# A change to a kernel

A Trainium2 kernel in raw Bass. Each change is traced through the code before it is run; then its result is given, and at the end why.

## The kernel

This version passes the check below. Parts that the changes do not touch are left out, as marked.

~~~python
import concourse.bass as bass
from concourse import mybir
from contextlib import ExitStack
def preln_gin_then_gcn(nc, x, src, dst, src_tiles, dst_tiles, features_of, epsilon, We, be, W1, b1, g1, beta1,
                       W2, b2, g2, beta2, Wl, bl, out):
    f32, f16, i32 = mybir.dt.float32, mybir.dt.float16, mybir.dt.int32
    ALU = mybir.AluOpType
    ACT = mybir.ActivationFunctionType
    N, D = x.shape
    E, DE = src.shape[0], We.shape[0]
    P = 128
    J = 4
    GE = P * J
    NG = 2 * -(-E // (2 * GE))
    NTILE = NG * J
    LIVE = -(-E // P)
    NL = LIVE // J
    G1, G2 = 5, 8
    SPARE_ROWS = 2 * G1
    GFULL = E // GE
    TFULL = E // P
    TREST = E - TFULL * P
    C = 8
    BN = P * C
    NB = -(-N // BN)
    TAIL = N - BN
    SEEN = ((NB - 1) * BN - TAIL) // C
    CN = 2 * C
    NBIG = -(-N // (P * CN))
    SEEN_BIG = (NBIG * P * CN - N) // CN
    BANK = 512
    PAD = N + SPARE_ROWS * P
    ROWS, W = out.shape
    EPS = 1e-5
    RB = 8
    RW = 1 << RB
    CW = 2 * -(-(PAD + 1) // (2 * RW))
    QW = 512
# ... lines 39 to 49 left out
    R, RH = 3, 2
# ... lines 51 to 54 left out
    table = out.rearrange("n w -> (n w)")[0:ROWS * D].rearrange("(n d) -> n d", d=D)
    beyond = out.rearrange("n w -> (n w)")[ROWS * D:ROWS * W].rearrange("(p f) -> p f", p=P)
    dis_tab = nc.dram_tensor("inv_sqrt_degree", (CW * RW, 1), f32, kind="Internal").ap()
    y1_s = nc.dram_tensor("y1_feature_major", (NB, P, BN), f32, kind="Internal").ap()
    def wait(eng, sem, value):
        if not (isinstance(value, int) and value <= 0):
            eng.wait_ge(sem, value)
# ... lines 62 to 76 left out
    def node_rows(t, k, lo=0):
        base = TAIL if tail(k) else BN * k
# ... lines 79 to 83 left out
    def flat(t):
        return t[:, :, :].rearrange("p a f -> p (a f)")
    ctx = ExitStack()
    with ctx:
        def sem(name):
            return ctx.enter_context(nc.semaphore(name))
        def sems(name, n):
            return [sem(f"{name}{m}") for m in range(n)]
        def spilt_sems(name):
            return {u: sem(f"{name}{u}") for u in SPILT}
        def sb(name, shape, dt=f32, scope=ctx):
            return scope.enter_context(nc.sbuf_tensor(name, shape, dt))
        def ring(name, n, shape, dt=f32, scope=ctx):
            return [sb(f"{name}{m}", shape, dt, scope) for m in range(n)]
        ident = sb("ident", [P, P])
        ORDER = 7
        order = sb("order", [P, ORDER * P])
        onward = order[:, 0:(ORDER - 1) * P]
        upto = order[:, P:ORDER * P]
        trash = sb("trash", [P, SPARE_ROWS])
        src_i = sb("src_i", [P, NG, J], i32)
        dst_i = sb("dst_i", [P, NG, J], i32)
        src_k = sb("src_k", [P, NG, J])
        dst_k = sb("dst_k", [P, NG, J])
        norm = sb("norm", [P, NG, J])
        w1 = sb("w1", [D, D])
        w2 = sb("w2", [D, D])
        wlT = sb("wlT", [D, D])
        blB = sb("blB", [P, D])
        gain = sb("gain", [P, CN + J])
        sign = sb("sign", [P, 2])
        lneps = sb("lneps", [P, 1])
        cols = sb("cols", [P, 7])
# ... lines 117 to 122 left out
        FREE = max(3 * HALVES * QW, NKEPT * BN - NG * J * D)
        spare = big[:, 0:FREE]
        iota_f = spare[:, FREE - QW // 2:FREE].bitcast(f16)
        number = spare[:, FREE - QW // 2 - 1:FREE - QW // 2]
        ends = spare[:, FREE - QW // 2 - 1 - NB:FREE - QW // 2 - 1]
# ... lines 128 to 131 left out
        psum = [ctx.enter_context(nc.psum_tensor(f"psum{n}", [P, 2 * BANK], f32)) for n in range(4)]
        pool_go = sem("pool_go"); dve_go = sem("dve_go"); a_iota = sem("a_iota")
        top_max = sem("top_max"); top_turned = sem("top_turned"); top_row = sem("top_row")
        s_kin = sems("s_kin", 2); s_pad = sem("s_pad"); s_same = sem("s_same"); s_gap = sem("s_gap"); s_hop = sem("s_hop"); s_dest = sem("s_dest")
        s_tot = sem("s_tot"); s_pay = sem("s_pay"); s_sent = sems("s_sent", 2); s_landed = sem("s_landed")
# ... lines 137 to 141 left out
        NS = NTILE // G1
# ... lines 143 to 149 left out
        def scatter(pool, g):
            def add(t):
                pool.indirect_dma_start(
                    out=table[:, :], out_offset=bass.IndirectOffsetOnAxis(ap=dest[:, t:t + 1], axis=0),
                    in_=flat(msgs)[:, t * D:(t + 1) * D], in_offset=None, compute_op=ALU.add).then_inc(s_sent[g % 2], 16)
# ... lines 155 to 158 left out
            if others:
                if g > 2:
                    pool.wait_ge(before, pool.value_load(hold[0:1, g - 1:g], min_val=16 * G1, max_val=16 * G1 * NS))
# ... lines 162 to 170 left out
        def pairs(same, j, lo, hi):
            base = j * (j + 1) // 2
# ... lines 173 to 177 left out
        def start_places(dve):
            dve.tensor_tensor(gap[:, :].rearrange("p (g j) -> p g j", j=SPARE_ROWS),
                              trash[:, :].rearrange("p (a j) -> p a j", a=1).broadcast_to((P, NTILE // SPARE_ROWS, SPARE_ROWS)),
                              flat(dst_k)[:, 0:NTILE].rearrange("p (g j) -> p g j", j=SPARE_ROWS), ALU.subtract).then_inc(s_gap, 1)
            dve.wait_ge(s_gap, 1)
        def compare(dve, g, same, keyT):
            dve.wait_ge(s_kin[g % 2], 16 * (g // 2 + 1))
            wait(dve, s_tot, g - len(same) + 1)
            if g == LASTS:
                dve.memset(keyT[g % 2][:, E - g * G1 * P:len(members(g)) * P], PAD).then_inc(s_pad, 1)
                dve.wait_ge(s_pad, 1)
            for j in members(g):
                t = g * G1 + j
                dve.scalar_tensor_tensor(out=pairs(same[g % len(same)], j, 0, j + 1), in0=keyT[g % 2][:, 0:(j + 1) * P],
                                         scalar=flat(dst_k)[:, t:t + 1], in1=upto[:, (ORDER - 2 - j) * P:(ORDER - 1) * P],
                                         op0=ALU.is_equal, op1=ALU.mult, accum_out=seen[:, t:t + 1]).then_inc(s_same, 1)
        def place(dve, g):
            dve.wait_ge(s_same, compared(g))
            dve.scalar_tensor_tensor(out=tiles(hop, g), in0=tiles(seen, g), scalar=1.0, in1=tiles(gap, g),
                                     op0=ALU.not_equal, op1=ALU.mult).then_inc(s_hop, 1)
            dve.wait_ge(s_hop, g + 1)
            dve.tensor_tensor(tiles(dest, g), tiles(hop, g), tiles(flat(dst_k), g), ALU.add).then_inc(s_dest, 1)
        def sums(pe, g, same, tot, depth):
# ... lines 201 to 203 left out
            for o in range(n):
                for j in range(o, n):
                    t = g * G1 + j
                    m = nc.tensor.matmul(tot[:, o * D:(o + 1) * D], pairs(same[g % len(same)], j, o, o + 1),
                                         flat(msgs)[:, t * D:(t + 1) * D], start=(j == o), stop=(j == n - 1))
            m.then_inc(s_tot, 1)
        def keep(act, g, tot):
            act.wait_ge(s_tot, g + 1)
            n = len(members(g))
            act.activation(flat(msgs)[:, g * G1 * D:(g * G1 + n) * D], tot[:, 0:n * D], ACT.Copy,
                           scale=sign[:, 0:1]).then_inc(s_pay, 1)
        with ExitStack() as edge_scope:
            WeB = sb("WeB", [P, J * D], f32, edge_scope)
# ... lines 217 to 223 stand in the diff
            in_ring = [t[:, :] for t in ring("n_x", XR // 2, [P, wide], f32, edge_scope)]
            LAST = [(NBIG - XR // 2 + n) % XR for n in range(XR // 2)]
            xb = [t.rearrange("p (c d) -> p c d", c=CN) for t in
                  [aside[LAST.index(u)] if u in LAST else in_ring.pop() for u in range(XR)]]
            n_xin = [sems(f"n_xin{h}_", XR) for h in range(2)]
            def big_rows(t, k, lo=0):
                base = N - P * CN if isinstance(k, int) and k == NBIG - 1 else P * CN * k
                return t[bass.ds(base + lo * CN, (P - lo) * CN), :].rearrange("(p c) d -> p (c d)", c=CN)
# ... lines 232 to 332 stand in the diff
            g_ea = sems("g_ea", 2); g_xs = sems("g_xs", 2); g_h = sem("g_h"); g_msg = sem("g_msg")
            g_ef = sem("g_ef"); g_er = sem("g_er")
            def layer_norm_and_messages(scope):
                EP = 3
                st = ring("n_st_", RN, [P, COLS, 6], f32, scope)
                means = ring("n_means", RN, [P, COLS], f32, scope); apart = sb("n_apart", [P, COLS], f32, scope)
                within = sb("n_within", [P, COLS], f32, scope); between = sb("n_between", [P, COLS], f32, scope)
                var = ring("n_var", RN, [P, COLS], f32, scope); sd = ring("n_sd_", RN, [P, COLS], f32, scope)
                iv = ring("n_iv_", RN, [P, COLS], f32, scope)
                rs = ring("n_rs_", RN, [P, COLS], f32, scope); nm = ring("n_nm_", RN, [P, COLS], f32, scope)
                hs = sb("g_hs", [P, J, D], f32, scope)
                CH = 4
                eaT = ring("g_eaT", 2, [J * DE, CH * P], f32, scope)
                ef = ring("g_ef_", 2, [P, J, D], f32, scope)
                ef_p = [psum[v][:, BANK:2 * BANK] for v in range(EP)]
                same_e = ring("e_same", 2, [P, PAIRS * P], f32, scope); keyT_e = [sb("e_key", [P, G1 * P], i32, scope), spare[:, 3 * wide:3 * wide + G1 * P].bitcast(i32)]
                top = sb("e_top", [P, NS], f32, scope); peak = sb("e_peak", [NS, 1], f32, scope)
                low = sb("e_low", [P, NS], f32, scope); bottom = sb("e_bottom", [NS, 1], f32, scope)
                row = ring("e_row_", 2, [1, EARLY], i32, scope); need_0 = sb("need_0", [1, EARLY], i32, scope)
                meets = sb("e_meets", [1, NS], f32, scope)
                def has_block(k):
                    return 0 <= k < NBIG
                def from_col(k):
                    return 0 if has_block(k) else CN
                def edges_of(k):
                    return msgs[:, k, :].rearrange("p (j d) -> p j d", j=J)
                def early_at(k):
                    g, rest = divmod(k - FIRST_AT, SPACING)
                    return g if rest == 0 and 0 <= g < PLACED else None
                def sync_program(sp):
                    def load(k):
                        if k >= RN:
                            store(k - RN)
# ... lines 366 to 374 stand in the diff
                        g = early_at(k + 2)
                        if g is not None:
                            wait(sp, s_same, G1 * (g - 1))
                            sp.dma_start(keyT_e[g % 2][:, :], dst[G1 * P * g:G1 * P * (g + 1)].rearrange(
                                "(a e) -> a e", a=1).broadcast_to((P, G1 * P))).then_inc(s_kin[g % 2], 16)
                    def edge_features(g):
                        c = g // CH
                        if g % CH == 0:
                            wait(sp, g_ef, CH * (c - 1))
                            n = min(CH, NL - g) * P
                            sp.dma_start(eaT[c % 2][:, 0:n], features_of[:, g * P:g * P + n]).then_inc(g_ea[c % 2], 16)
                    def store(k):
# ... lines 387 to 393 stand in the diff
                    sp.wait_ge(s_pay, PLACED)
                    sp.wait_ge(g_msg, NL)
                    for k in range(NBIG - XR, NBIG - XR // 2):
# ... lines 397 to 403 stand in the diff
                            pool.indirect_dma_start(
# ... lines 405 to 410 stand in the diff
                        scatter(pool, g)
                def vector_program(dve):
                    def stats(k):
                        u = k % RN
                        wait(dve, n_nm, k - RN + 1)
                        if has_block(k):
                            for c in range(CN):
                                if c % C == 0:
                                    dve.wait_ge(n_xin[c // C][k % XR], 16 * (k // XR + 1))
                                dve.bn_stats(st[u][:, c, :], xb[k % XR][:, c, :]).then_inc(n_st, 1)
                        dve.wait_ge(g_xs[k % 2], 16 * J * (k // 2 + 1))
                        for j in range(J):
                            dve.bn_stats(st[u][:, CN + j, :], edges_of(k)[:, j, :]).then_inc(n_st, 1)
                    def chains(k, m):
                        if k is not None:
                            u, lo = k % RN, from_col(k)
                            even, odd = st[u][:, lo:COLS, 0:3], st[u][:, lo:COLS, 3:6]
                            dve.wait_ge(n_st, COLS * k + COLS - lo)
                            dve.tensor_tensor(apart[:, lo:COLS], even[:, :, 1], odd[:, :, 1], ALU.subtract).then_inc(n_ap, 1)
# ... lines 430 to 433 left out
                        if k is not None:
                            dve.wait_ge(n_ap, k + 1)
                            dve.scalar_tensor_tensor(out=between[:, lo:COLS], in0=apart[:, lo:COLS], scalar=D / 4, in1=apart[:, lo:COLS],
                                                     op0=ALU.mult, op1=ALU.mult).then_inc(n_ch, 1)
                            dve.tensor_tensor(within[:, lo:COLS], even[:, :, 2], odd[:, :, 2], ALU.add).then_inc(n_ch, 1)
                        if m is not None:
                            dve.wait_ge(n_iv, m + 1)
                            dve.tensor_tensor(rs[v][:, at:COLS], gain[:, at:COLS], iv[v][:, at:COLS], ALU.mult).then_inc(n_rs, 1)
                        if k is not None:
                            dve.tensor_tensor(means[u][:, lo:COLS], even[:, :, 1], odd[:, :, 1], ALU.add).then_inc(n_mn, 1)
                            dve.wait_ge(n_ch, 2 * (k + 1))
                            dve.tensor_tensor(var[u][:, lo:COLS], between[:, lo:COLS], within[:, lo:COLS], ALU.add).then_inc(n_mv, 1)
                        if m is not None:
                            dve.wait_ge(n_rs, m + 1)
                            dve.wait_ge(n_mn, m + 1)
                            dve.scalar_tensor_tensor(out=nm[v][:, at:COLS], in0=means[v][:, at:COLS], scalar=-0.5, in1=rs[v][:, at:COLS],
                                                     op0=ALU.mult, op1=ALU.mult).then_inc(n_nm, 1)
                    def messages(g):
# ... lines 452 to 454 left out
                        for j in range(J):
                            m = dve.tensor_scalar(hs[:, j, :], edges_of(g)[:, j, :], rs[u][:, CN + j:CN + j + 1], nm[u][:, CN + j:CN + j + 1],
                                                  ALU.mult, ALU.add)
# ... lines 458 to 460 left out
                        dve.scalar_tensor_tensor(out=msgs[:, g, :], in0=flat(hs), scalar=0.0, in1=flat(ef[g % 2]),
                                                 op0=ALU.max, op1=ALU.add).then_inc(g_msg, 1)
                    def blocks_needed(step):
                        if step == 0:
                            dve.tensor_reduce(top[:, :], first_tiles(NS), mybir.AxisListType.X, ALU.max).then_inc(top_max, 1)
                            dve.tensor_reduce(low[:, :], first_tiles(NS)[:, :, 1:G1], mybir.AxisListType.X, ALU.min).then_inc(top_max, 1)
                        if step == 1:
                            dve.wait_ge(top_turned, 1)
                            dve.tensor_reduce(peak[:, :], psum[3][0:NS, 0:P], mybir.AxisListType.X, ALU.max).then_inc(top_max, 1)
                            dve.tensor_reduce(bottom[:, :], psum[3][0:NS, P:2 * P], mybir.AxisListType.X, ALU.min).then_inc(top_max, 1)
                        if step == 2:
                            dve.wait_ge(top_turned, 2)
                            dve.tensor_copy(row[0][:, :], psum[3][0:1, BANK:BANK + EARLY]).then_inc(top_row, 1)
                            dve.tensor_copy(meets[:, :], psum[3][0:1, BANK + NS:BANK + 2 * NS]).then_inc(top_row, 1)
                            dve.wait_ge(top_row, 2)
                            dve.tensor_tensor(meets[:, 0:NS - 1], psum[3][0:1, BANK:BANK + NS - 1], meets[:, 1:NS], ALU.is_ge).then_inc(top_row, 1)
                            dve.tensor_scalar(row[1][:, :], row[0][:, :], (P * CN).bit_length() - 1, None, ALU.logical_shift_right).then_inc(top_row, 1)
                            dve.wait_ge(top_row, 4)
# ... lines 479 to 496 stand in the diff
                            compare(dve, g, same_e, keyT_e)
                            place(dve, g)
                def scalar_program(act):
                    def root(k):
                        u, lo = k % RN, from_col(k)
                        act.wait_ge(n_mv, k + 1)
                        act.activation(sd[u][:, lo:COLS], var[u][:, lo:COLS], ACT.Sqrt, bias=lneps[:, 0:1], scale=1.0 / D).then_inc(n_sd, 1)
                    def apply(k):
                        u = k % RN
                        act.wait_ge(n_nm, k + 1)
                        for c in range(CN):
                            a = act.activation(xb[k % XR][:, c, :], xb[k % XR][:, c, :], ACT.Relu, bias=nm[u][:, c:c + 1],
                                               scale=rs[u][:, c:c + 1])
                            if c % C == C - 1:
                                a.then_inc(n_h, 1)
                    def features(g):
# ... lines 513 to 524 stand in the diff
                            root(k + 2)
                        g = early_at(k - 2)
                        if g is not None:
                            keep(act, g, psum[3])
                def tensor_program(pe):
                    def features(g):
                        c = g // CH
                        pe.wait_ge(g_ea[c % 2], 16 * (c // 2 + 1))
# ... lines 533 to 545 stand in the diff
                        g = early_at(k - 2)
                        if g is not None:
                            if g == 0:
                                pe.wait_ge(top_row, 3)
                            sums(pe, g, same_e, psum[3], 1)
                return sync_program, gpsimd_program, vector_program, scalar_program, tensor_program
            ln_sp, ln_pool, ln_dve, ln_act, ln_pe = layer_norm_and_messages(edge_scope)
        def stat_slices(k, y):
# ... lines 554 to 560 left out
        bn_chain = sem("bn_chain"); bn_root = sem("bn_root")
        def batch_norm(dve, n):
            mvt, tmp = bn_mv[n], bn_tmp[n]
            b, g, beta = (cols[:, 3 * n + m:3 * n + m + 1] for m in range(3))
# ... lines 565 to 567 left out
            link(dve.bn_aggr(mvt[:, 0:2], flat(stat)), 1)
            dve.wait_ge(bn_root, n + 1)
            link(dve.reciprocal(tmp[:, 1:2], tmp[:, 0:1]), 2)
            link(dve.tensor_tensor(bn_s[:, n:n + 1], g, tmp[:, 1:2], ALU.mult), 3)
            link(dve.tensor_tensor(tmp[:, 2:3], mvt[:, 0:1], b, ALU.add), 4)
            link(dve.tensor_tensor(tmp[:, 3:4], b, tmp[:, 2:3], ALU.subtract), 5)
            link(dve.scalar_tensor_tensor(out=bn_t[:, n:n + 1], in0=tmp[:, 3:4], scalar=bn_s[:, n:n + 1], in1=beta,
                                          op0=ALU.mult, op1=ALU.add), 6)
        def bn_square_root(act, n):
            mvt, tmp = bn_mv[n], bn_tmp[n]
            act.wait_ge(bn_chain, 6 * n + 1)
            act.activation(tmp[:, 0:1], mvt[:, 1:2], ACT.Sqrt, bias=lneps[:, 0:1]).then_inc(bn_root, 1)
# ... lines 580 to 583 left out
        d_got = sem("d_got"); dis_ready = sem("dis_ready")
        def gather_degrees(pool, lo, hi):
            for t in range(lo, hi):
                pool.indirect_dma_start(
                    out=flat(norm)[:, t:t + 1], out_offset=None, in_=dis_tab[:, :],
                    in_offset=bass.IndirectOffsetOnAxis(ap=flat(src_i)[:, t:t + 1], axis=0)).then_inc(d_got, 16)
# ... lines 590 to 596 left out
        y1_in = spilt_sems("y1_in"); p3_xin = sems("p3_xin", B); columns = sem("columns")
        def load_y1(sp, sem, i, u):
            sp.dma_start(ys[SPILT.index(u)][:, :], spilled(y1_s, B * i + u)).then_inc(sem[u], 16)
# ... lines 600 to 613 left out
        w_min = sem("w_min"); w_turned = sem("w_turned"); w_step = sem("w_step")
        a_hot = sem("a_hot"); a_step = sem("a_step"); a_used = sem("a_used"); a_deg = sem("a_deg"); a_rt = sem("a_rt")
        a_dis = sem("a_dis"); a_half = sem("a_half"); a_clear = sem("a_clear"); a_turned = sem("a_turned"); a_out = sem("a_out"); a_copied = sem("a_copied")
        p1_in = sems("p1_in", B); p1_tp = sem("p1_tp"); p1_hT = sem("p1_hT"); p1_y = sem("p1_y"); p1_bn = sem("p1_bn")
        p1_ev = sem("p1_ev"); p1_out = spilt_sems("p1_out")
        def scatter_and_first_pass(scope):
# ... lines 620 to 624 left out
            def scratch(n, dt=f32, home="rows"):
                lo = used[home]
# ... lines 627 to 639 left out
            inv, root = zb
# ... lines 641 to 656 left out
            def sync_program(sp):
# ... lines 658 to 663 left out
                for g in range(PLACED + 2, NS):
                    if g == PLACED + 3:
                        for k in range(NBIG - XR // 2, NBIG):
                            sp.wait_ge(n_out[k % XR], 16 * (k // XR + 1))
# ... lines 668 to 670 left out
                    sp.dma_start(keyT[g % 2][:, 0:n], dst[G1 * P * g:G1 * P * g + n].rearrange(
                        "(a e) -> a e", a=1).broadcast_to((P, n))).then_inc(s_kin[g % 2], 16)
                for u in range(XR):
                    sp.wait_ge(n_out[u], 16 * ((NBIG - u + XR - 1) // XR))
                sp.wait_ge(a_turned, 1)
                sp.wait_ge(w_step, 4)
                def store(k):
# ... lines 678 to 681 left out
                    sp.dma_start(spilled(y1_s, k), ys[SPILT.index(u)][:, :]).then_inc(p1_out[u], 16)
                for k in range(NB):
# ... lines 684 to 688 left out
                    sp.wait_ge(s_landed, sp.value_load(need_1[0:1, k:k + 1], min_val=1, max_val=NS))
                    sp.dma_start(rows[k % B].rearrange("p c d -> p (c d)"), node_rows(table, k)).then_inc(p1_in[k % B], 16)
# ... lines 691 to 698 left out
            def gpsimd_program(pool):
# ... lines 700 to 702 left out
                pool.wait_ge(s_sent[(NS - 1) % 2], 16 * (G1 * ((NS - 1) // 2) + len(members(NS - 1))))
# ... lines 704 to 706 left out
            def vector_program(dve):
                def split_keys():
                    dve.tensor_copy(key_i, flat(src_k)).then_inc(a_half, 1)
# ... lines 710 to 714 left out
                    dve.tensor_scalar(half_f[1], half_i[1], 0.5, None, ALU.add).then_inc(a_half, 1)
                    dve.wait_ge(a_half, 5)
                def one_hots(g):
                    wait(dve, a_used, G1 * (g - 1))
                    for j in members(g):
                        t = G1 * g + j
                        dve.tensor_scalar(hot_r[t % (2 * G1)], iota_f[:, 0:RW], half_f[0][:, t:t + 1], None, ALU.is_equal).then_inc(a_hot, 1)
                def counts_apart():
                    dve.wait_ge(a_copied, HALVES)
                    for h in range(HALVES):
                        lo, hi = h * CW, (h + 1) * CW
                        dve.tensor_tensor(twice[:, lo:hi - 1], upward[:, lo:hi - 1], upward[:, lo + 1:hi], ALU.subtract).then_inc(a_deg, 1)
                        dve.tensor_tensor(twice[:, hi - 1:hi], upward[:, hi - 1:hi], upward[:, lo:lo + 1], ALU.add).then_inc(a_deg, 1)
                def at_least_one():
                    dve.wait_ge(a_out, 2)
                    dve.tensor_scalar(root, inv, 1.0, None, ALU.max).then_inc(a_rt, 1)
# ... lines 731 to 898 left out
        def second_pass(scope):
            def sync_program(sp):
                def load(i, u):
                    k = B * i + u
                    if not in_sbuf(u) and not in_first_turn(i):
                        wait(sp, p2_z, k - B + 1)
                        load_y1(sp, y1_in, i, u)
# ... lines 906 to 954 left out
        def third_pass_and_layer_1(scope):
            place_at = [0]
            def later(n):
                lo = place_at[0]
# ... lines 959 to 978 left out
            def block(k, n, count=1):
# ... lines 980 to 984 left out
            def sync_program(sp):
# ... lines 986 to 989 left out
                def load(k):
                    if k < WIDER + XN:
                        sp.wait_ge(p3_x2, k - XN + 1)
                    elif k < WIDER + B:
                        sp.wait_ge(p3_out[k % B], 16 * (k // B))
                    else:
                        sp.wait_ge(p3_x2, k - B + 1)
                    load_x(sp, k)
                def store(k):
                    sp.wait_ge(p3_x2, k + 1)
                    lo = SEEN if tail(k) else 0
# ... lines 1001 to 1004 left out
                def keys(k):
# ... lines 1006 to 1156 left out
            def scalar_program(act):
# ... lines 1158 to 1178 left out
                def root(k):
                    act.wait_ge(m_mv, k + 1)
                    act.activation(sd[k % R][:, :], mv[k % R][:, :, 1], ACT.Sqrt, bias=lneps[:, 0:1]).then_inc(m_sd, 1)
# ... lines 1182 to 1275 left out
        with nc.Block() as block:
            @block.sync
            def _(sp):
                ln_sp(sp)
                d1_sp(sp)
                p2_sp(sp)
                p3_sp(sp)
            @block.gpsimd
            def _(pool):
                ln_pool(pool)
                d1_pool(pool)
                p3_pool(pool)
            @block.vector
            def _(dve):
                ln_dve(dve)
                d1_dve(dve)
                p2_dve(dve)
                p3_dve(dve)
            @block.scalar
            def _(act):
                ln_act(act)
                d1_act(act)
                p2_act(act)
                p3_act(act)
            @block.tensor
            def _(pe):
                ln_pe(pe)
                d1_pe(pe)
                p2_pe(pe)
                p3_pe(pe)
# ... lines 1306 to 1333 left out
~~~

## The check

Each version is built for the chip and then run in the instruction-level simulator with its race detector on. The run must end, and the outputs must be finite and agree with the reference within bounds. A version can fail by a data race, a semaphore race, a deadlock, NaN or inf, wrong values, a read of memory that it has not written, or a refusal by the build. The simulator fills memory that was never written with NaN and refuses most reads of bytes that still belong to an earlier tile.

## Change 1, to the kernel above

~~~diff
--- before.py
+++ after.py
@@ -217,7 +217,7 @@
             beB = sb("beB", [1, J * D], f32, edge_scope)
             ones = sb("ones", [1, P], f32, edge_scope)
             RN, XR = 4, 6
-            EARLY_BIG = 2
+            EARLY_BIG = 3
             wide = CN * D
             assert spare.shape[1] >= 3 * wide + G1 * P + QW // 2 + 1 + NB
             aside = [spare[:, n * wide:(n + 1) * wide] for n in range(XR // 2)]
@@ -232,101 +232,109 @@
             def load_big(sp, i, u, h):
                 part = slice(h * wide // 2, (h + 1) * wide // 2)
                 sp.dma_start(xb[u].rearrange("p c d -> p (c d)")[:, part], big_rows(x, XR * i + u)[:, part]).then_inc(n_xin[h][u], 16)
-            params = sem("params"); indices = sem("indices"); cleared = sem("cleared"); const = sem("const")
-            turned = sem("turned"); keys = sem("keys"); placed = sem("placed"); sized = sem("sized"); emptied = sem("emptied"); wl_turned = sem("wl_turned")
-            N_PARAMS = 2 * J + 4 + 1 + 7
-            with ExitStack() as scope:
-                wl = sb("wl", [D, D], f32, scope)
-                w1_raw = sb("w1_raw", [D, D], f32, scope)
-                epst = sb("epst", [P, 1], f32, scope)
-                eps1 = sb("eps1", [P, 2], f32, scope)
-                unit = sb("unit", [P, CN], f32, scope)
-                trash_i = sb("trash_i", [P, SPARE_ROWS], i32, scope)
-                zeros = sb("zeros", [P, (ROWS - N) // P * D], f32, scope)
-                iota_i = sb("iota_i", [P, QW], i32, scope); number_i = sb("number_i", [P, 1], i32, scope); ends_i = sb("ends_i", [P, NB], i32, scope)
-                held_i = sb("held_i", [1, NS], i32, scope)
-                with nc.Block() as block:
-                    @block.sync
-                    def _(sp):
-                        sp.dma_start(flat(src_i), src_tiles[:, :]).then_inc(indices, 16)
-                        sp.dma_start(flat(dst_i), dst_tiles[:, :]).then_inc(indices, 16)
-                        sp.wait_ge(cleared, 1)
-                        for j in range(J):
-                            sp.dma_start(WeB[DE * j:DE * (j + 1), D * j:D * (j + 1)], We[:, :]).then_inc(params, 16)
-                            sp.dma_start(beB[0:1, D * j:D * (j + 1)], be.rearrange("(a d) -> a d", a=1)).then_inc(params, 16)
-                        sp.wait_ge(const, 10)
-                        sp.dma_start(table[N:ROWS, :].rearrange("(p r) d -> p (r d)", p=P), zeros[:, :]).then_inc(emptied, 16)
-                        for lo in range(0, beyond.shape[1], zeros.shape[1]):
-                            n = min(zeros.shape[1], beyond.shape[1] - lo)
-                            sp.dma_start(beyond[:, lo:lo + n], zeros[:, 0:n]).then_inc(emptied, 16)
-                        for u in range(EARLY_BIG):
-                            for h in range(2):
-                                load_big(sp, 0, u, h)
-                        sp.wait_ge(params, 16 * N_PARAMS)
-                        sp.wait_ge(emptied, 16 * (1 + -(-beyond.shape[1] // zeros.shape[1])))
-                    @block.scalar
-                    def _(act):
-                        act.dma_start(epst[:, :], epsilon.rearrange("(a d) -> a d", a=1).broadcast_to((P, 1))).then_inc(params, 16)
-                        for w, t in ((W1, w1_raw), (W2, w2), (Wl, wl)):
-                            act.dma_start(t[:, :], w[:, :]).then_inc(params, 16)
-                        act.dma_start(blB[:, :], bl.rearrange("(a d) -> a d", a=1).broadcast_to((P, D))).then_inc(params, 16)
-                        for n, v in enumerate((b1, g1, beta1, b2, g2, beta2, bl)):
-                            act.dma_start(cols[:, n:n + 1], v.rearrange("(p a) -> p a", a=1)).then_inc(params, 16)
-                    @block.gpsimd
-                    def _(pool):
-                        pool.memset(WeB[:, :], 0.0).then_inc(cleared, 1)
-                        pool.memset(ident[:, :], 0.0).then_inc(const, 1)
-                        pool.memset(order[:, :], 1.0).then_inc(const, 1)
-                        pool.memset(ones[:, :], 1.0).then_inc(const, 1)
-                        pool.memset(zeros[:, :], 0.0).then_inc(const, 1)
-                        pool.memset(lneps[:, :], EPS).then_inc(const, 1)
-                        pool.iota(trash_i[:, :], pattern=[[P, SPARE_ROWS]], base=N, channel_multiplier=1).then_inc(const, 1)
-                        pool.wait_ge(const, 6)
-                        pool.affine_select(out=ident[:, :], in_=ident[:, :], compare_op=ALU.not_equal, fill=1.0,
-                                           base=0, pattern=[[-1, P]], channel_multiplier=1).then_inc(const, 1)
-                        pool.affine_select(out=order[:, (ORDER - 1) * P:ORDER * P], in_=order[:, (ORDER - 1) * P:ORDER * P], compare_op=ALU.is_ge,
-                                           fill=0.0, base=0, pattern=[[-1, P]], channel_multiplier=1).then_inc(const, 1)
-                        pool.affine_select(out=order[:, 0:P], in_=order[:, 0:P], compare_op=ALU.is_ge,
-                                           fill=0.0, base=0, pattern=[[1, P]], channel_multiplier=-1).then_inc(const, 1)
-                        pool.tensor_copy(trash[:, :], trash_i[:, :]).then_inc(const, 1)
-                        pool.wait_ge(turned, 2)
-                        for t in (src_k, dst_k):
-                            pool.affine_select(out=t[:, GFULL:NG, :], in_=t[:, GFULL:NG, :], compare_op=ALU.is_gt,
-                                               fill=float(PAD), base=E - GFULL * GE,
-                                               pattern=[[-GE, NG - GFULL], [-P, J]], channel_multiplier=-1).then_inc(keys, 1)
-                        pool.iota(iota_i[:, :], pattern=[[1, QW]], base=0, channel_multiplier=0).then_inc(a_iota, 1)
-                        pool.iota(number_i[:, :], pattern=[[1, 1]], base=1, channel_multiplier=1).then_inc(a_iota, 1)
-                        pool.iota(ends_i[:, :], pattern=[[BN, NB]], base=BN, channel_multiplier=0).then_inc(a_iota, 1)
-                        pool.iota(held_i[:, :], pattern=[[16 * G1, NS // 2], [0, 2]], base=0, channel_multiplier=0).then_inc(a_iota, 1)
-                        pool.wait_ge(a_iota, 4)
-                        pool.tensor_copy(held[:, :], held_i[:, :]).then_inc(a_iota, 1)
-                        pool.tensor_copy(iota_f[:, :], iota_i[:, :]).then_inc(a_iota, 1)
-                        pool.tensor_copy(number[:, :], number_i[:, :]).then_inc(a_iota, 1)
-                        pool.tensor_copy(ends[:, :], ends_i[:, :]).then_inc(a_iota, 1)
-                    @block.vector
-                    def _(dve):
-                        dve.wait_ge(indices, 16 * 2)
-                        for k, i in ((src_k, src_i), (dst_k, dst_i)):
-                            dve.tensor_copy(flat(k), flat(i)).then_inc(turned, 1)
-                        dve.wait_ge(params, 16 * N_PARAMS)
-                        dve.memset(unit[:, :], 1.0).then_inc(sized, 1)
-                        dve.memset(sign[:, 1:2], 1.0).then_inc(sized, 1)
-                        dve.memset(gain[:, CN:CN + J], 1.0).then_inc(sized, 1)
-                        dve.tensor_scalar(eps1[:, 0:1], epst[:, :], 1.0, None, ALU.add).then_inc(sized, 1)
-                        dve.wait_ge(sized, 4)
-                        dve.tensor_scalar(eps1[:, 1:2], eps1[:, 0:1], 0.0, None, ALU.is_lt).then_inc(sized, 1)
-                        dve.wait_ge(sized, 5)
-                        dve.tensor_scalar(sign[:, 0:1], eps1[:, 1:2], -2.0, 1.0, ALU.mult, ALU.add).then_inc(sized, 1)
-                        dve.wait_ge(sized, 6)
-                        dve.tensor_scalar(gain[:, 0:CN], unit[:, :], eps1[:, 0:1], sign[:, 0:1], ALU.mult, ALU.mult).then_inc(sized, 1)
-                        dve.tensor_scalar(w1[:, :], w1_raw[:, :], sign[:, 0:1], None, ALU.mult).then_inc(sized, 1)
-                        dve.wait_ge(wl_turned, 1)
-                        dve.tensor_copy(wlT[:, :], psum[2][:, 0:D]).then_inc(placed, 1)
-                    @block.tensor
-                    def _(pe):
-                        pe.wait_ge(const, 10)
-                        pe.wait_ge(params, 16 * N_PARAMS)
-                        nc.tensor.transpose(psum[2][:, 0:D], wl[:, :], ident[:, :]).then_inc(wl_turned, 1)
+            params = sem("params"); weights = sem("weights"); indices = sem("indices"); dst_indices = sem("dst_indices")
+            cleared = sem("cleared"); const = sem("const"); zeroed = sem("zeroed"); marks = sem("marks")
+            turned = sem("turned"); placed = sem("placed"); sized = sem("sized"); emptied = sem("emptied"); wl_turned = sem("wl_turned")
+            MARKS = 2 + 2 + 5
+            N_PARAMS = 2 * J + 1
+            N_WEIGHTS = 3 + 1 + 7
+            SETUP = XR - 2
+            assert SETUP in LAST and XR - 1 in LAST
+            zeros = aside[LAST.index(XR - 1)][:, 0:(ROWS - N) // P * D]
+            N_EMPTIED = 1 + -(-beyond.shape[1] // zeros.shape[1])
+            used_aside = [0]
+            def setup_only(n, dt=f32):
+                lo = used_aside[0]
+                used_aside[0] = lo + n
+                assert used_aside[0] <= wide
+                t = aside[LAST.index(SETUP)][:, lo:lo + n]
+                return t if dt == f32 else t.bitcast(dt)
+            wl, epst, eps1 = setup_only(D), setup_only(1), setup_only(2)
+            trash_i, iota_i, number_i = setup_only(SPARE_ROWS, i32), setup_only(QW, i32), setup_only(1, i32)
+            ends_i, held_i = setup_only(NB, i32), setup_only(NS, i32)[0:1, :]
+            def sync_setup(sp):
+                sp.dma_start(flat(src_i), src_tiles[:, :]).then_inc(indices, 16)
+                for h in range(2):
+                    load_big(sp, 0, 0, h)
+                sp.dma_start(flat(dst_i), dst_tiles[:, :]).then_inc(dst_indices, 16)
+                sp.wait_ge(cleared, 1)
+                for j in range(J):
+                    sp.dma_start(WeB[DE * j:DE * (j + 1), D * j:D * (j + 1)], We[:, :]).then_inc(params, 16)
+                    sp.dma_start(beB[0:1, D * j:D * (j + 1)], be.rearrange("(a d) -> a d", a=1)).then_inc(params, 16)
+            def sync_empty(sp):
+                sp.wait_ge(zeroed, 1)
+                sp.dma_start(table[N:ROWS, :].rearrange("(p r) d -> p (r d)", p=P), zeros).then_inc(emptied, 16)
+                for lo in range(0, beyond.shape[1], zeros.shape[1]):
+                    n = min(zeros.shape[1], beyond.shape[1] - lo)
+                    sp.dma_start(beyond[:, lo:lo + n], zeros[:, 0:n]).then_inc(emptied, 16)
+            def scalar_setup(act):
+                act.dma_start(epst, epsilon.rearrange("(a d) -> a d", a=1).broadcast_to((P, 1))).then_inc(params, 16)
+                for w, t in ((W1, w1[:, :]), (W2, w2[:, :]), (Wl, wl)):
+                    act.dma_start(t, w[:, :]).then_inc(weights, 16)
+                act.dma_start(blB[:, :], bl.rearrange("(a d) -> a d", a=1).broadcast_to((P, D))).then_inc(weights, 16)
+                for n, v in enumerate((b1, g1, beta1, b2, g2, beta2, bl)):
+                    act.dma_start(cols[:, n:n + 1], v.rearrange("(p a) -> p a", a=1)).then_inc(weights, 16)
+                act.wait_ge(const, 4)
+            def gpsimd_setup(pool):
+                pool.memset(WeB[:, :], 0.0).then_inc(cleared, 1)
+                pool.memset(lneps[:, :], EPS).then_inc(const, 1)
+                pool.memset(ones[:, :], 1.0).then_inc(const, 1)
+                pool.memset(ident[:, :], 0.0).then_inc(const, 1)
+                pool.wait_ge(const, 3)
+                pool.affine_select(out=ident[:, :], in_=ident[:, :], compare_op=ALU.not_equal, fill=1.0,
+                                   base=0, pattern=[[-1, P]], channel_multiplier=1).then_inc(const, 1)
+                pool.wait_ge(indices, 16)
+            def gpsimd_ramps(pool):
+                pool.wait_ge(zeroed, 2)
+                pool.affine_select(out=order[:, (ORDER - 1) * P:ORDER * P], in_=order[:, (ORDER - 1) * P:ORDER * P], compare_op=ALU.is_ge,
+                                   fill=0.0, base=0, pattern=[[-1, P]], channel_multiplier=1).then_inc(marks, 1)
+                pool.affine_select(out=order[:, 0:P], in_=order[:, 0:P], compare_op=ALU.is_ge,
+                                   fill=0.0, base=0, pattern=[[1, P]], channel_multiplier=-1).then_inc(marks, 1)
+                pool.iota(trash_i, pattern=[[P, SPARE_ROWS]], base=N, channel_multiplier=1).then_inc(a_iota, 1)
+                pool.wait_ge(turned, 2)
+                for t in (src_k, dst_k):
+                    pool.affine_select(out=t[:, GFULL:NG, :], in_=t[:, GFULL:NG, :], compare_op=ALU.is_gt,
+                                       fill=float(PAD), base=E - GFULL * GE,
+                                       pattern=[[-GE, NG - GFULL], [-P, J]], channel_multiplier=-1).then_inc(marks, 1)
+                pool.iota(iota_i, pattern=[[1, QW]], base=0, channel_multiplier=0).then_inc(a_iota, 1)
+                pool.iota(number_i, pattern=[[1, 1]], base=1, channel_multiplier=1).then_inc(a_iota, 1)
+                pool.iota(ends_i, pattern=[[BN, NB]], base=BN, channel_multiplier=0).then_inc(a_iota, 1)
+                pool.iota(held_i, pattern=[[16 * G1, NS // 2], [0, 2]], base=0, channel_multiplier=0).then_inc(a_iota, 1)
+                pool.wait_ge(a_iota, 5)
+                pool.tensor_copy(trash[:, :], trash_i).then_inc(marks, 1)
+                pool.tensor_copy(held[:, :], held_i).then_inc(marks, 1)
+                pool.tensor_copy(iota_f[:, :], iota_i).then_inc(marks, 1)
+                pool.tensor_copy(number[:, :], number_i).then_inc(marks, 1)
+                pool.tensor_copy(ends[:, :], ends_i).then_inc(marks, 1)
+            def vector_setup(dve):
+                dve.memset(zeros, 0.0).then_inc(zeroed, 1)
+                dve.memset(order[:, :], 1.0).then_inc(zeroed, 1)
+                dve.memset(gain[:, :], 1.0).then_inc(sized, 1)
+                dve.memset(sign[:, 1:2], 1.0).then_inc(sized, 1)
+                dve.wait_ge(params, 16 * N_PARAMS)
+                dve.tensor_scalar(eps1[:, 0:1], epst, 1.0, None, ALU.add).then_inc(sized, 1)
+                dve.wait_ge(sized, 3)
+                dve.tensor_scalar(eps1[:, 1:2], eps1[:, 0:1], 0.0, None, ALU.is_lt).then_inc(sized, 1)
+                dve.wait_ge(sized, 4)
+                dve.tensor_scalar(sign[:, 0:1], eps1[:, 1:2], -2.0, 1.0, ALU.mult, ALU.add).then_inc(sized, 1)
+                dve.wait_ge(sized, 5)
+                dve.tensor_scalar(gain[:, 0:CN], gain[:, 0:CN], eps1[:, 0:1], sign[:, 0:1], ALU.mult, ALU.mult).then_inc(sized, 1)
+                dve.wait_ge(sized, 6)
+                dve.wait_ge(indices, 16)
+                dve.wait_ge(dst_indices, 16)
+                for k, i in ((src_k, src_i), (dst_k, dst_i)):
+                    dve.tensor_copy(flat(k), flat(i)).then_inc(turned, 1)
+            def vector_weights(dve):
+                dve.wait_ge(weights, 16 * N_WEIGHTS)
+                dve.tensor_scalar(w1[:, :], w1[:, :], sign[:, 0:1], None, ALU.mult).then_inc(placed, 1)
+                dve.wait_ge(wl_turned, 1)
+                dve.tensor_copy(wlT[:, :], psum[2][:, 0:D]).then_inc(placed, 1)
+            def tensor_setup(pe):
+                pe.wait_ge(const, 4)
+                pe.wait_ge(params, 16 * N_PARAMS)
+            def tensor_weights(pe):
+                pe.wait_ge(weights, 16 * N_WEIGHTS)
+                nc.tensor.transpose(psum[2][:, 0:D], wl, ident[:, :]).then_inc(wl_turned, 1)
             COLS = CN + J
             n_st = sem("n_st"); n_ch = sem("n_ch"); n_ap = sem("n_ap"); n_mn = sem("n_mn"); n_mv = sem("n_mv"); n_sd = sem("n_sd"); n_iv = sem("n_iv")
             n_rs = sem("n_rs"); n_nm = sem("n_nm"); n_h = sem("n_h"); n_out = sems("n_out", XR); n_landed = sem("n_landed")
@@ -366,9 +374,13 @@
                         if k >= XR:
                             sp.wait_ge(n_out[k % XR], 16 * (k // XR))
                             sp.sem_inc(n_landed, 1)
+                        if k == SETUP:
+                            sp.wait_ge(marks, MARKS)
+                            sp.wait_ge(placed, 2)
+                            sp.wait_ge(sized, 6)
+                        if k == XR - 1:
+                            sp.wait_ge(emptied, 16 * N_EMPTIED)
                         if k >= EARLY_BIG:
-                            if k == EARLY_BIG:
-                                sp.wait_ge(g_xs[0], 16 * J)
                             for h in range(2):
                                 load_big(sp, k // XR, k % XR, h)
                         edge_features(k)
@@ -387,7 +399,15 @@
                         sp.wait_ge(n_h, 2 * (k + 1))
                         lo = SEEN_BIG if k == NBIG - 1 else 0
                         sp.dma_start(big_rows(table, k, lo), xb[k % XR][lo:P].rearrange("p c d -> p (c d)")).then_inc(n_out[k % XR], 16)
-                    for k in range(NL):
+                    sync_setup(sp)
+                    load(0)
+                    for h in range(2):
+                        load_big(sp, 0, 1, h)
+                    sync_empty(sp)
+                    sp.wait_ge(g_xs[0], 16 * J)
+                    for h in range(2):
+                        load_big(sp, 0, 2, h)
+                    for k in range(1, NL):
                         load(k)
                     for k in range(NL - RN, NBIG):
                         store(k)
@@ -397,7 +417,10 @@
                         sp.wait_ge(n_out[k % XR], 16 * (k // XR + 1))
                         sp.sem_inc(n_landed, 1)
                 def gpsimd_program(pool):
+                    gpsimd_setup(pool)
                     for g in range(NL):
+                        if g == 2:
+                            gpsimd_ramps(pool)
                         wait(pool, g_xs[g % 2], 16 * J * (g // 2))
                         pool.sem_inc(pool_go, 1)
                         for j in range(J):
@@ -405,6 +428,7 @@
                                 out=msgs[:, g, j * D:(j + 1) * D], out_offset=None, in_=x[:, :],
                                 in_offset=bass.IndirectOffsetOnAxis(ap=src_i[:, g, j:j + 1], axis=0)).then_inc(g_xs[g % 2], 16)
                     pool.wait_ge(top_row, 6)
+                    pool.wait_ge(emptied, 16 * N_EMPTIED)
                     for g in range(EARLY):
                         pool.wait_ge(n_landed, pool.value_load(need_0[0:1, g:g + 1], min_val=1, max_val=NBIG))
                         pool.sem_inc(pool_go, 1)
@@ -479,18 +503,22 @@
                             dve.scalar_tensor_tensor(out=hold[:, 0:NS - 1], in0=meets[:, 0:NS - 1], scalar=float(16 * G1), in1=held[:, 0:NS - 1],
                                                      op0=ALU.mult, op1=ALU.add).then_inc(top_row, 1)
                             dve.tensor_scalar(need_0[:, :], row[1][:, :], 1.0, float(NBIG), ALU.add, ALU.min).then_inc(top_row, 1)
+                    vector_setup(dve)
                     stats(0)
                     chains(0, None)
                     chains(None, 0)
                     stats(1)
                     chains(1, None)
-                    start_places(dve)
                     for k in range(NL):
+                        if k == 1:
+                            vector_weights(dve)
+                            dve.wait_ge(marks, MARKS)
+                            start_places(dve)
                         if k + 2 < NL:
                             stats(k + 2)
                         chains(k + 2 if k + 2 < NL else None, k + 1 if k + 1 < NL else None)
                         messages(k)
-                        blocks_needed(k)
+                        blocks_needed(k - 1)
                         g = early_at(k)
                         if g is not None:
                             dve.wait_ge(g_msg, k + 1)
@@ -513,12 +541,14 @@
                         act.wait_ge(g_ef, g + 1)
                         wait(act, g_msg, g - 1)
                         act.activation(flat(ef[g % 2]), ef_p[g % EP], ACT.Relu).then_inc(g_er, 1)
+                    scalar_setup(act)
                     root(0)
-                    root(1)
                     features(0)
                     for k in range(NL):
                         if has_block(k):
                             apply(k)
+                        if k == 0:
+                            root(1)
                         if k + 1 < NL:
                             features(k + 1)
                         if k + 2 < NL:
@@ -533,13 +563,16 @@
                         wait(pe, g_er, g - EP + 1)
                         nc.tensor.matmul(ef_p[g % EP], ones[0:1, :], beB[0:1, :], start=True, stop=False)
                         nc.tensor.matmul(ef_p[g % EP], eaT[c % 2][:, g % CH * P:(g % CH + 1) * P], WeB[:, :], start=False, stop=True).then_inc(g_ef, 1)
+                    tensor_setup(pe)
                     for k in range(NL):
                         features(k)
-                        if k == 1:
+                        if k == 0:
+                            tensor_weights(pe)
+                        if k == 2:
                             pe.wait_ge(top_max, 2)
                             nc.tensor.transpose(psum[3][0:NS, 0:P], top[:, :], ident[:, :])
                             nc.tensor.transpose(psum[3][0:NS, P:2 * P], low[:, :], ident[:, :]).then_inc(top_turned, 1)
-                        if k == 2:
+                        if k == 3:
                             pe.wait_ge(top_max, 4)
                             nc.tensor.transpose(psum[3][0:1, BANK:BANK + NS], peak[:, :], ident[0:NS, 0:NS])
                             nc.tensor.transpose(psum[3][0:1, BANK + NS:BANK + 2 * NS], bottom[:, :], ident[0:NS, 0:NS]).then_inc(top_turned, 1)
~~~

### Trace

1. The hunks, in order.
- `EARLY_BIG` goes from 2 to 3.
- The setup `Block` goes. Its work becomes helpers: `sync_setup`, `sync_empty`, `scalar_setup`, `gpsimd_setup`, `gpsimd_ramps`, `vector_setup`, `vector_weights`, `tensor_setup`, `tensor_weights`. Its scratch moves into `xb[4]` (`SETUP`), and `zeros` into `xb[5]`. New semaphores are `weights`, `dst_indices`, `zeroed` and `marks`; `keys` goes.
- `load` gains waits at k = 4 and k = 5 and loses the `g_xs` wait.
- The SP head issues setup, `load(0)`, block 1, the emptying, the `g_xs` wait and block 2.
- Pool runs setup first, the ramps before gather 2, and waits on `emptied` before scatters.
- DVE runs setup first; weights and `start_places` come at k = 1; `blocks_needed` is one trip later.
- ACT moves `root(1)` behind `apply(0)`.
- PE gets setup, the `wl` transpose after `features(0)`, and the two transpose steps at k = 2 and 3.

2. Totals of the new semaphores. `params`: SP issues 2J = 8 DMAs and ACT one (`epst`), so 9 = `N_PARAMS`. `weights`: 3 matrices, `blB` and 7 columns make 11 = `N_WEIGHTS`. `const`: `lneps`, `ones`, `ident` make 3, the select makes 4. `marks`: 2 order selects, 2 key selects, 5 copies make 9 = `MARKS`. `a_iota`: trash, ramp, number, ends, held make 5, as waited. `sized`: two memsets and `eps1` make 3, then 4, 5, 6. `placed` ends at 2. `emptied` is one plus the loop trips, as `N_EMPTIED` says. All agree.

3. Do the waits below a total admit a foreign increment? `zeroed >= 1` is met by the memset of `zeros`, which DVE issues before that of `order`; the Trainium skill gives VectorE a strict FIFO queue. `const >= 3` precedes the fourth increment, on the waiting engine itself. DMA semaphores are awaited at their full counts. `g_xs[0] >= 16 * J` is exact for group 0, since Pool waits for that same value before group 2's gathers. Closed.

4. Does the scratch fit, and does it overlap? `wide` is CN * D = 16 * D. The setup columns are D + 1 + 2 + 10 + 512 + 1 + NB + NS, checked by an assert against `wide`. `iota_f`, `number` and `ends` lie at the end of `spare`, which the kept assert keeps above 3 * wide + G1 * P; `keyT_e[1]` lies between. So the copies do not overwrite their sources. The asserts on `LAST` depend on NBIG, whose inputs are not printed; so do the widths of NB, NS and `zeros`.

5. Is scratch overwritten early by a block load? Blocks 0, 1, 2 and 3 go to `xb[0..3]`, none of them 4 or 5. At `load(4)` SP waits for `marks` 9 (Pool has copied every ramp), `placed` 2 (the transpose has read `wl`, and DVE has copied its result) and `sized` 6 (`epst` and `eps1` have been read). At `load(5)` it waits for all emptying DMAs. Both waits precede `load_big` in the code. Every reader is covered.

6. Who writes each moved operand before its first read? `WeB` is cleared on Pool, then `cleared` gates SP's DMAs, and PE waits for `params` 9 and `const` 4. `ones` and `ident` fall under `const` 4, as does `lneps` for ACT. `src_i` is awaited by Pool before the gathers. `gain` is finished when DVE passes `sized` 6, before `chains`. `dst_k`, `trash`, `order`, `held` reach DVE after `marks` 9 at k = 1, before `start_places` and before step 0 of `blocks_needed`. `w1` is loaded directly and scaled in place after `weights` 11. Pool's in-place selects on `order` and the keys wait for `zeroed` 2 and `turned` 2. Pool to Pool, the iota outputs are awaited at 5 before the copies, as the Trainium skill's warning on unsynchronised Pool cores requires.

7. Can the start hang? SP needs `cleared` (Pool's first memset), `zeroed` 1 (DVE's first memset), then gather 0, which needs only `indices`. DVE's setup needs `params`, `indices` and `dst_indices`, all issued by SP before any wait on DVE's later work. Ramps come before gather 2 and need only DVE setup; DVE first needs gather 2 in `stats(2)` at k = 0, after that setup. No cycle there.

8. Can k = 1 and `load(4)` hang? `vector_weights` needs `wl_turned`; PE gives it after `features(0)`, which needs `eaT` from `load(0)` and `params`. DVE's trip 0 needs block 2, issued by SP before `load(1)`. SP at `load(4)` does `store(0)`, needing `apply(0)`, which needs `n_nm` 1 from `chains(None, 0)`. `placed` 2 arrives before `stats(3)`, so DVE does not need block 4 to give it. Clear.

9. Does the ACT order close? `root(0)`, `features(0)`, `apply(0)`, `root(1)`. DVE's `chains(None, 0)` needs only `root(0)`; `chains(2, 1)` needs `root(1)`, which needs `n_mv` 2 from `chains(1, None)`, already issued. `features(0)` needs PE's first product. `messages(0)` needs `g_er` 1, before `root(1)`. No cycle.

10. The shifted block steps. DVE does step 0 at k = 1 (`top_max` 2), PE transposes at k = 2, DVE does step 1 at k = 2 (`top_max` 4), PE transposes at k = 3, DVE does step 2 at k = 3. PE's `features(k)` comes before each wait, so DVE's messages are not starved. `sums` into `psum[3]` at `early_at(k - 2)` waits for `top_row` 3, the last PSUM read. This holds for FIRST_AT of 1 or more; its value is left out.

11. Is there a PSUM bank conflict? `wl` goes into `psum[2][:, 0:D]`, the first bank; `ef_p[2]` uses columns 512 to 1023, the second. DVE's copy of `wlT` can meet PE writes or ACT reads only in other banks. A different bank is what the Trainium skill asks for.

12. Do scatters and later passes lose the old block's closing order? Pool waits for `emptied` itself before its scatters, and SP does at k = 5. `blB` and `cols` are complete behind DVE's `weights` wait at k = 1, DVE writes `w1` and `wlT` there, and other engines' later waits on DVE's compute cover all four. `a_iota` now ends at 5 rather than 8; no printed line outside setup waits on it, and the left-out lines cannot be judged. Three more semaphores net cannot be totalled.

13. No fault emerges. The riskiest new access is `load_big` of block 4 over the setup scratch, closed by `sp.wait_ge(marks, MARKS)` with `placed` 2 and `sized` 6. The remaining doubt is the hidden constants behind the asserts and FIRST_AT. The forecast is a pass.

Verdict before the run: it passes the check (chance of passing: 75 in 100).

### Result

The version passed the check. It also gave the right result on a Trainium2 chip.

## Why change 1 passed

A near version failed with a data race:

~~~text
RaceCondition: Single-core race (core 0)
READ(ident) without proper synchronization with prior op WRITE(ident) which is Pool instruction #8, but this READ is only synchronized with Pool instructions through #4.
Prior Instruction I-2664 :  PL Memset out=[dt.float32@ident_set:[[128, 128], [1, 128]]] mode=Const constant=0  update:S[const]++1
Current Instruction I-2665 :  PL TensorScalarAffineSelect out=[dt.float32@ident_set:[[128, 128], [1, 128]]] in=[R[Pool_val_1065353216_2666], dt.float32@ident_set:[[128, 128], [1, 128]]] base=0 pattern=[[-1, 128]] channel_multiplier=1 compare_op=AluOpType.not_equal fill_value=nan  update:S[const]++1
~~~

From that version to this one:

~~~diff
--- before.py
+++ after.py
@@ -281,4 +281,5 @@
                 pool.memset(ones[:, :], 1.0).then_inc(const, 1)
                 pool.memset(ident[:, :], 0.0).then_inc(const, 1)
+                pool.wait_ge(const, 3)
                 pool.affine_select(out=ident[:, :], in_=ident[:, :], compare_op=ALU.not_equal, fill=1.0,
                                    base=0, pattern=[[-1, P]], channel_multiplier=1).then_inc(const, 1)
@@ -511,8 +512,7 @@
                     for k in range(NL):
                         if k == 1:
+                            vector_weights(dve)
                             dve.wait_ge(marks, MARKS)
                             start_places(dve)
-                        if k == SETUP - 1:
-                            vector_weights(dve)
                         if k + 2 < NL:
                             stats(k + 2)
~~~

The change drops the old setup block and with it `pool.wait_ge(const, 6)`, which stood between the memset of `ident` and the `affine_select` that reads and rewrites it. The new `pool.wait_ge(const, 3)` takes its place: `lneps`, `ones` and `ident` give exactly three increments, so the memset has completed.

The near version lacks that line, and the message names this pair: the `ident` memset I-2664, Pool instruction #8, against the select I-2665, synchronised only through #4. The rule comes from the message: a Pool instruction that reads bytes which the previous Pool instruction wrote needs a wait or an explicit drain between them. Both operands cover 128 partitions, so each core would reread its own share; what a chip does without the wait is not run.

The second hunk closes a likely deadlock, not run. With `vector_weights` at `SETUP - 1`, which is 3, DVE would reach `stats(4)` at k = 2 first. That needs block 4, and SP holds block 4 behind `sp.wait_ge(placed, 2)`, which only `vector_weights` satisfies. At k = 1 it precedes `stats(3)`.

The reuse of `xb[4]` and `xb[5]` as scratch is closed by SP's waits on `marks`, `placed`, `sized` and `emptied`.

The trace in hindsight. The forecast was right. Step 8 decided the placement of `vector_weights`, step 5 the scratch. Step 7 is false at "all issued by SP": ACT issues the ninth `params` DMA, `epst`, as step 2 counts. Its "needs only `indices`" also fails, since Pool first passes `pool.wait_ge(const, 3)`. Neither makes a cycle. The `ident` pair was never closed as a Pool-to-Pool hazard: step 3 treats `const` only as a count, and step 6 covers only the iota outputs. Step 6 also overstates the warning it cites, which is for partitions that a different core wrote: the 128-row iotas and their copies stay on each core's own share, so that wait rests on the rule in the message. Step 9's `g_er` wait for `messages(0)` and its link from `root` to `chains`, through `n_iv`, rest on left-out lines; step 10 on the unseen FIRST_AT. The result settles the doubts about the asserts, FIRST_AT and the semaphore total.

To carry over. When a setup block is dissolved into engine programs, check each Pool instruction that reads what the previous Pool instruction wrote for a wait or an explicit drain. Check also that a helper which frees a buffer runs before its own engine first waits for that buffer's load.
